# A change to a kernel

A Trainium2 kernel in raw Bass. Each change is traced through the code before it is run; then its result is given, and at the end why.

## The inputs

From the reference program:

~~~python
kernel_name = 'mk_metaformer_d2_conv_nchw2048_r4_70dbf0'
~~~

The reference program's inputs, by name, type and shape:

~~~text
x: float32 [4, 512, 16, 16]
L0_conv_w1: float32 [64, 512]
L0_conv_b1: float32 [64]
L0_conv_w2: float32 [64, 512]
L0_conv_b2: float32 [64]
L0_conv_w3: float32 [512, 512]
L0_conv_b3: float32 [512]
L0_conv_alpha: float32 [1]
L0_ffn_ln_weight: float32 [512]
L0_ffn_router_weight: float32 [512, 16]
L0_ffn_gate_up_proj: float32 [16, 512, 2048]
L0_ffn_down_proj: float32 [16, 1024, 512]
L0_ffn_shared_gate_w: float32 [512, 1024]
L0_ffn_shared_up_w: float32 [512, 1024]
L0_ffn_shared_down_w: float32 [1024, 512]
L1_conv_W: float32 [512, 512, 9, 1]
L1_conv_b: float32 [512]
L1_ffn_w1: float32 [1408, 512]
L1_ffn_w2: float32 [1408, 512]
L1_ffn_w3: float32 [512, 1408]
~~~

## The kernel

This version passes the check below. Parts that the changes do not touch are left out, as marked.

~~~python
from contextlib import ExitStack
import numpy as np
import concourse.bass as bass
from concourse import mybir
from concourse.alu_op_type import AluOpType as ALU
FP32 = mybir.dt.float32
BF16 = mybir.dt.bfloat16
U32 = mybir.dt.uint32
F16 = mybir.dt.float16
F8 = mybir.dt.float8e4
ACT = mybir.ActivationFunctionType
AX = mybir.AxisListType
P = 128
BATCH, C, IMH, IMW = 4, 512, 16, 16
SP = IMH * IMW
TOK = BATCH * SP
NT = TOK // P
KC = C // P
D = 64
EXPERTS, TOPK = 16, 4
FF = 1024
CAP = 320
MAX_ROUNDS = -(-TOK // CAP)
ROUND_SLOTS = EXPERTS * CAP
SLOTS = MAX_ROUNDS * ROUND_SLOTS
UNIT_COLS = -(-CAP // P)
SLOT_COLS = (MAX_ROUNDS * EXPERTS + 1) * UNIT_COLS
NARROW = 2 * P
# ... lines 29 to 33 left out
GROUP = 4
ABS_PARTS = 4
ABS_TILES = 4
FH = FF // P
PIECE = 2048
PIECES = 6
RING = 3
HALF = TOK // 2
DOWN_K = 4
# ... lines 43 to 48 stand in the diff
    v, cols = gu_view(piece), slice(j * 256, (j + 1) * 256)
    return [(v[:, :, 0, :], gate[:, :, cols]), (v[:, :, 1, :], up[:, :, cols])]
def shared_sources(io):
    return (io["sgate"].rearrange("(k p) f -> p k f", p=P), io["sup"].rearrange("(k p) f -> p k f", p=P),
# ... lines 53 to 55 left out
    V, n = nc.vector, out.shape[-1]
# ... lines 57 to 64 left out
def attention_and_routing(nc, io, keep):
    ctx = ExitStack()
    with ctx:
        def sb(name, shape, dt=FP32):
            return ctx.enter_context(nc.sbuf_tensor(name, shape, dt))
        def bank(name):
            return ctx.enter_context(nc.psum_tensor(name, [P, 512], FP32))
        def sem(name):
            return ctx.enter_context(nc.semaphore(name))
        raw = keep["raw"]
        x_cm = raw[:, :, :].rearrange("p a (k t) -> p (a k) t", k=KC // 2)
        x_tm = keep["x_tm"]
        xn_tm = sb("xn_tm", [P, NT, C])
        xn_cm = sb("xn_cm", [P, KC, TOK])
        w12 = sb("w12", [P, KC, 2 * D])
        w3 = sb("w3", [P, KC, C])
        b12 = sb("b12", [D, 2])
        b3 = sb("b3", [P, C])
        part = sb("part", [P, C])
        alpha = sb("alpha", [P, 1])
        lnw = sb("lnw", [P, C])
        router = sb("router", [P, KC, EXPERTS])
# ... lines 87 to 92 left out
        psum_row = sb("psum_row", [P, NT])
        gain = sb("gain", [P, NT])
        prob_t = sb("prob_t", [P, 2, SP])
        stats1 = sb("stats1", [P, NT, 6])
# ... lines 97 to 105 stand in the diff
        top_at = sb("top_at", [P, NT, 8], U32)
        top_at_f = sb("top_at_f", [P, NT, TOPK])
        elog = sb("elog", [P, NT, EXPERTS])
        esum = sb("esum", [P, NT])
        resum = sb("resum", [P, NT])
        etop = sb("etop", [P, NT, TOPK])
        expert_ids = sb("expert_ids", [P, EXPERTS])
        onehot = sb("onehot", [P, TOPK, NT, EXPERTS])
        mask = sb("mask", [P, NT, EXPERTS])
        before = sb("before", [P, NT, EXPERTS])
        totals = sb("totals", [P, NT, EXPERTS])
        run = sb("run", [P, NT + 1, EXPERTS])
        wraps = sb("wraps", [P, MAX_ROUNDS, NT, EXPERTS])
        slot_e = sb("slot_e", [P, NT, EXPERTS])
        base = sb("base", [P, EXPERTS])
        picked = sb("picked", [P, TOPK, NT, EXPERTS])
# ... lines 122 to 124 left out
        room = sb("room", [P, MAX_ROUNDS, EXPERTS])
# ... lines 126 to 132 left out
        ternary, inv_ws = keep["ternary"], keep["inv_ws"]
        ident = keep["ident"]
        aff, slots, rounds = keep["aff"], keep["slots"], keep["rounds"]
        token_ids, narrow, places = keep["token_ids"], keep["narrow"], keep["places"]
# ... lines 137 to 142 left out
        x_in = [sem(f"x_in{n}") for n in range(BATCH)]
# ... lines 144 to 169 left out
        zn_ready = sem("zn_ready")
        zn_turned = sem("zn_turned")
        zn_cm_ready = sem("zn_cm_ready")
        routed = sem("routed")
        shifted_ready = sem("shifted_ready")
# ... lines 175 to 187 stand in the diff
        def _(sp):
            for n in range(BATCH):
                sp.dma_start(x_cm[:, :, n * SP:(n + 1) * SP],
                             io["x"][n].rearrange("(k p) h w -> p k (h w)", p=P)).then_inc(x_in[n], 16)
            sp.wait_ge(w_in, 9 * 16)
            for i, name in enumerate(("f1", "f2", "f3")):
                sp.dma_start(weights[:, i, :].rearrange("p (k m) -> p k m", m=io[name].shape[1]),
                             io[name].rearrange("(k p) m -> p k m", p=P)).then_inc(last_in[i], 16)
            sp.wait_ge(x_turned, NT)
# ... lines 197 to 206 stand in the diff
            pool.memset(ident[:, :], 0.0).then_inc(pool_step, 1)
            pool.memset(ones[:, :], 1.0).then_inc(pool_step, 1)
            pool.wait_ge(pool_step, 2)
            pool.affine_select(out=ident[:, :], in_=ident[:, :], compare_op=ALU.not_equal, fill=1.0,
# ... lines 211 to 213 left out
            pool.iota(expert_ids[:, :], pattern=[[1, EXPERTS]], base=0, channel_multiplier=0,
                      allow_small_or_imprecise_dtypes=True).then_inc(const_ready, 1)
            pool.iota(base[:, :], pattern=[[CAP, EXPERTS]], base=0, channel_multiplier=0,
# ... lines 217 to 228 left out
        def _(act):
# ... lines 230 to 234 left out
            act.dma_start(b3[:, :], io["b3"].rearrange("(a b) -> a b", a=1).to_broadcast([P, C])).then_inc(w_in, 16)
            act.dma_start(alpha[:, :], io["alpha"].rearrange("(a b) -> a b", a=1).to_broadcast([P, 1])).then_inc(w_in, 16)
            act.dma_start(lnw[:, :], io["lnw"].rearrange("(a b) -> a b", a=1).to_broadcast([P, C])).then_inc(w_in, 16)
            act.dma_start(router[:, :, :], io["router"].rearrange("(k p) m -> p k m", p=P)).then_inc(w_in, 16)
            for t in range(NT):
                act.wait_ge(x_turned, t + 1)
                nc.scalar.copy(x_tm[:, t, :], pa[t % 2][:, :]).then_inc(x_kept, 1)
            def xn_copy(t):
                act.wait_ge(xn_turned, t + 1)
                nc.scalar.copy(xn_cm[:, :, t * P:(t + 1) * P],
# ... lines 245 to 258 left out
            def sum_abs(j):
                i, part = divmod(j, ABS_PARTS)
                n = KC * W1 // ABS_PARTS
                if part == 0:
# ... lines 263 to 265 left out
                nc.scalar.activation(abs_w[:, 0:n], weights[:, i, part * n:(part + 1) * n], ACT.Abs,
                                     accum_out=abs_part[:, i, part:part + 1]).then_inc(abs_ready, 1)
# ... lines 268 to 270 left out
            def zn_copy(t):
# ... lines 272 to 274 left out
                nc.scalar.copy(zn_cm[:, t % 2, :, :],
# ... lines 276 to 281 left out
            for s in range(NT):
# ... lines 283 to 294 left out
                nc.scalar.copy(prob_t[:, s % 2, :], pt[:, 0:SP]).then_inc(prob_t_ready, 1)
# ... lines 296 to 309 left out
        def _(pe):
            pe.wait_ge(const_ready, 2)
            for t in range(NT):
                if t % 2 == 0:
                    pe.wait_ge(x_in[t // 2], 16)
                if t >= 2:
                    pe.wait_ge(x_kept, t - 1)
                for k in range(KC):
                    mm = nc.tensor.transpose(pa[t % 2][:, k * P:(k + 1) * P], x_cm[:, k, t * P:(t + 1) * P],
                                             ident[:, :])
                mm.then_inc(x_turned, 1)
            def turn_xn(t):
# ... lines 322 to 324 left out
                for k in range(KC):
                    mm = nc.tensor.transpose(pb[t % 2][:, k * P:(k + 1) * P], xn_tm[:, t, k * P:(k + 1) * P],
                                             ident[:, :])
# ... lines 328 to 370 left out
            def turn_zn(t):
                pe.wait_ge(zn_ready, t + 1)
# ... lines 373 to 424 left out
        def _(dve):
# ... lines 426 to 435 left out
            def normalise(tiles):
# ... lines 437 to 445 left out
                for t in tiles:
                    V.tensor_scalar(xn_tm[:, t, :], x_tm[:, t, :], mv[:, t, 0:1], rstd[:, t:t + 1],
                                    ALU.subtract, ALU.mult).then_inc(xn_ready, 1)
# ... lines 449 to 452 left out
            def add_assembly(s):
# ... lines 454 to 456 left out
                link(V.tensor_tensor(part[:, :], pa[s % 2][:, :], b3[:, :], ALU.add))
                V.scalar_tensor_tensor(x_tm[:, s, :], part[:, :], 0.0, x_tm[:, s, :],
# ... lines 459 to 468 left out
            def make_tokens(tiles):
                t0, t1 = tiles[0], tiles[-1] + 1
                settle()
                for t in tiles:
# ... lines 473 to 475 left out
                for i, t in enumerate(tiles):
                    step(V.tensor_scalar(zn(t), x_tm[:, t, :], mv1[:, t, 0:1], rstd1[:, t:t + 1],
                                         ALU.subtract, ALU.mult))
                    if i:
                        weigh(tiles[i - 1], steps[0] - 1)
                weigh(tiles[-1], steps[0])
            def weigh(t, made):
                dve.wait_ge(dve_step, made)
                V.tensor_tensor(zn(t), zn(t), lnw[:, :], ALU.mult).then_inc(zn_ready, 1)
# ... lines 485 to 492 left out
            for s in range(NT):
# ... lines 494 to 501 left out
                if s == GROUP:
                    dve.wait_ge(abs_summed, 1)
                    link(V.tensor_scalar(inv_ws[:, :], abs_all[:, :], 1.0 / (C * W1), QEPS, ALU.mult, ALU.max))
                    V.reciprocal(w_scale[:, :], inv_ws[:, :]).then_inc(scale_ready, 1)
                    make_tokens(FIRST)
                if s == GROUP + 1:
                    dve.wait_ge(scale_ready, 1)
                    link(V.tensor_scalar(weights[:, 2, :], weights[:, 2, :], w_scale[:, 2:3], ROUND, ALU.mult, ALU.add))
                if s == GROUP + 2:
# ... lines 511 to 517 left out
            link(V.tensor_copy(logits[:, :, :], pe_[:, 0:NT * EXPERTS].rearrange("p (t e) -> p t e", e=EXPERTS)))
# ... lines 519 to 524 left out
            V.tensor_tensor(elog[:, :, :], logits[:, :, :], best.to_broadcast([P, NT, EXPERTS]), ALU.subtract).then_inc(shifted_ready, 1)
            V.tensor_tensor(etop[:, :, :], top[:, :, 0:TOPK], best.to_broadcast([P, NT, TOPK]), ALU.subtract).then_inc(shifted_ready, 1)
            settle()
            link(V.tensor_copy(top_at_f[:, :, :], top_at[:, :, 0:TOPK]))
            for k in range(TOPK):
                step(V.tensor_tensor(onehot[:, k, :, :],
                                     top_at_f[:, :, k:k + 1].to_broadcast([P, NT, EXPERTS]),
                                     expert_ids[:, :].rearrange("p (o e) -> p o e", o=1).to_broadcast([P, NT, EXPERTS]),
# ... lines 533 to 544 left out
            link(V.tensor_copy(totals[:, :, :], ps[:, P:2 * P].rearrange("p (t e) -> p t e", e=EXPERTS)))
            for t in range(NT):
                link(V.tensor_tensor(run[:, t + 1, :], run[:, t, :], totals[:, t, :], ALU.add))
            link(V.tensor_tensor(before[:, :, :], ps[:, 0:P].rearrange("p (t e) -> p t e", e=EXPERTS),
                                 run[:, 0:NT, :], ALU.add))
            step(V.tensor_tensor(slot_e[:, :, :], before[:, :, :],
                                 base[:, :].rearrange("p (o e) -> p o e", o=1).to_broadcast([P, NT, EXPERTS]), ALU.add))
            for r in range(1, MAX_ROUNDS):
                step(V.tensor_scalar(wraps[:, r, :, :], before[:, :, :], float(r * CAP), float(ROUND_SLOTS - CAP),
# ... lines 554 to 563 left out
            for r in range(MAX_ROUNDS):
                step(V.tensor_scalar(room[:, r, :], run[:, NT, :], float(r * CAP + NARROW), None, ALU.is_le))
# ... lines 566 to 569 left out
            for r in range(1, MAX_ROUNDS):
                step(V.tensor_scalar(most2[:, r:r + 1], most[:, :], float(r * CAP), None, ALU.is_gt))
# ... lines 572 to 574 left out
THIRD = CAP - 2 * P
def tiles_of(n):
    return [min(P, n - j * P) for j in range(-(-n // P))]
def experts(nc, io, keep):
    ctx = ExitStack()
    with ctx:
        def sb(name, shape, dt=FP32):
            return ctx.enter_context(nc.sbuf_tensor(name, shape, dt))
        def bank(name):
            return ctx.enter_context(nc.psum_tensor(name, [P, 512], FP32))
        def sem(name):
            return ctx.enter_context(nc.semaphore(name))
        x_tm, ident, rounds, narrow = keep["x_tm"], keep["ident"], keep["rounds"], keep["narrow"]
        aff, slots, token_ids, places = keep["aff"], keep["slots"], keep["token_ids"], keep["places"]
        raw_last = sb("raw_last", [P, PIECE])
        raw = [keep["raw"][:, 0, :], keep["raw"][:, 1, :], raw_last[:, :]]
        w_hi = sb("w_hi", [P, RING, PIECE], F16)
        w_lo = sb("w_lo", [P, RING, PIECE], F16)
        rows = keep["rows"]
        slot_ids = sb("slot_ids", [P, UNIT_COLS], U32)
        lists = sb("lists", [P, SLOT_COLS], U32)
        place16 = sb("place16", [P, SLOT_COLS], F16)
        at_int = sb("at_int", [P, 2, NT * TOPK], U32)
# ... lines 598 to 605 stand in the diff
        h_lo = sb("h_lo", [P, FH, HALF], F16)
        y_sb = sb("y_sb", [P, 3, C])
        third = sb("third", [P, KC, THIRD])
        got = sb("got", [P, BACK_RING, C])
        conv, bias = got[:, 0:KC, :], got[0:1, KC, :]
        conv_hi, conv_lo = keep["conv_hi"], keep["conv_lo"]
        bias_hi, bias_lo = keep["bias_hi"], keep["bias_lo"]
        mv, rstd = keep["scan_mv"], keep["scan_rstd"]
# ... lines 614 to 618 left out
        turn_ps = [gate_ps[0], up_ps[0], gate_ps[1], up_ps[1]]
        third_ps = y_ps[2][:, 0:KC * THIRD].rearrange("p (k n) -> p k n", k=KC)
        raw_in = [sem(f"raw_in{j}") for j in range(RING)]
# ... lines 622 to 628 stand in the diff
        ids_ready = sem("ids_ready")
        rows_in = sem("rows_in")
        rows_turned = sem("rows_turned")
        x_hi_ready = sem("x_hi_ready")
        x_lo_ready = sem("x_lo_ready")
        gu_summed = sem("gu_summed")
# ... lines 635 to 637 left out
        h_ready = sem("h_ready")
# ... lines 639 to 647 left out
        conv_hi_ready = sem("conv_hi_ready")
        dve_step = sem("dve_step2")
        block = ctx.enter_context(nc.Block())
# ... lines 651 to 656 stand in the diff
            return piece.rearrange("p (k c) -> p k c", k=DOWN_K)
        def rounds_of(eng):
            return eng.value_load(rounds[0:1, 0:1], min_val=1, max_val=MAX_ROUNDS)
        @block.sync
        def _(sp):
            def load(U, j, sources):
                slot = j % RING
                sp.wait_ge(split_ready, U * (2 * PIECES) + (2 * j + 2))
                for dst, src in sources:
                    sp.dma_start(dst, src).then_inc(raw_in[slot], 16)
            def pieces(U, gate, up, down, first, last):
                for j in range(first, last):
                    if j < 4:
                        load(U, j, gate_up_piece(raw[j % RING], j, gate, up))
                    else:
# ... lines 672 to 677 stand in the diff
            pieces(0, *shared, 2, PIECES)
            sp.dma_start(conv, io["conv_w"].rearrange("(k p) m -> p k m", p=P)).then_inc(conv_in, 16)
            sp.dma_start(bias, io["conv_b"].rearrange("(a b) -> a b", a=1)).then_inc(conv_in, 16)
            n = rounds_of(sp)
            with sp.Fori(0, n) as r:
# ... lines 683 to 705 stand in the diff
                base = u * CAP
                pool.dma_start(io["slot_y"][bass.ds(base, 2 * P), :].rearrange("(j p) c -> p j c", p=P),
                               y_sb[:, 0:2, :]).then_inc(y_out, 16)
                pool.dma_start(io["slot_y"][bass.ds(base + 2 * P, CAP - 2 * P), :],
                               y_sb[0:CAP - 2 * P, 2, :]).then_inc(y_out, 16)
                pool.wait_ge(y_out, u * 32 + 32)
                pool.sem_inc(y_free, 1)
            def bring_back(source):
                for i in range(NT * TOPK):
                    k, t = divmod(i, NT)
                    if i >= BACK_RING:
                        pool.wait_ge(added, i - BACK_RING + 1)
                    pool.indirect_dma_start(
# ... lines 719 to 724 stand in the diff
            with pool.Fori(0, n * EXPERTS) as u:
                gather(u + 1)
                store(u)
            pool.wait_ge(rows_in, n * (EXPERTS * 48) + 48)
            pool.nop(nofuse=True)
# ... lines 730 to 734 left out
        def _(act):
            S = nc.scalar
            def hi(U, j, part):
                act.wait_ge(raw_in[j % RING], (U * (PIECES // RING) + j // RING) * 32 + 32)
                if j == 0:
                    act.wait_ge(gu_summed, U * FH)
                elif j == 1:
                    act.wait_ge(half_summed, U)
                elif j == 2:
                    act.wait_ge(y_summed, U)
                else:
                    act.wait_ge(gu_summed, U * FH + 2 * (j - 2))
                c = slice(part * PIECE // 2, (part + 1) * PIECE // 2)
                S.mul(w_hi[:, j % RING, c], raw[j % RING][:, c], W_SCALE).then_inc(hi_ready, 1)
            def hidden(U, m, n):
                act.wait_ge(gu_summed, U * FH + m + 1)
                S.activation(gated[:, m % 2, 0:n], gate_ps[m % 2][:, 0:n], ACT.Silu, scale=1.0 / W_SCALE).then_inc(silu_ready, 1)
                act.wait_ge(hid_ready, U * FH + m + 1 + 2)
                S.copy(h_hi[:, m, 0:n], hid[:, m % 2, 0:n]).then_inc(h_hi_ready, 1)
            def turn(i, n):
                for k in range(KC):
                    act.wait_ge(rows_turned, i * KC + k + 1)
                    S.copy(x_hi[:, k, 0:n], turn_ps[k][:, 0:n]).then_inc(x_hi_ready, 1)
            def take(u):
                act.wait_ge(y_summed, u + 2)
                act.wait_ge(y_free, u + 1)
                for j in range(2):
                    S.mul(y_sb[:, j, :], y_ps[j][:, :], 1.0 / W_SCALE)
                S.copy(y_sb[0:THIRD, 2, :], y_ps[3][0:THIRD, :]).then_inc(y_taken, 1)
# ... lines 764 to 795 stand in the diff
            V = nc.vector
            done = [0]
            def step(ins):
# ... lines 799 to 804 left out
            def lo(U, j, part):
                dve.wait_ge(hi_ready, U * (2 * PIECES) + (2 * j + part + 1))
                c = slice(part * PIECE // 2, (part + 1) * PIECE // 2)
                V.scalar_tensor_tensor(w_lo[:, j % RING, c], raw[j % RING][:, c], W_SCALE, w_hi[:, j % RING, c],
                                       ALU.mult, ALU.subtract).then_inc(split_ready, 1)
            def hidden(U, m, n):
                dve.wait_ge(silu_ready, U * FH + m + 1)
                V.scalar_tensor_tensor(hid[:, m % 2, 0:n], up_ps[m % 2][:, 0:n], 1.0 / W_SCALE, gated[:, m % 2, 0:n],
                                       ALU.mult, ALU.mult).then_inc(hid_ready, 1)
                dve.wait_ge(h_hi_ready, U * FH + m + 1)
                V.tensor_tensor(h_lo[:, m, 0:n], hid[:, m % 2, 0:n], h_hi[:, m, 0:n],
                                ALU.subtract).then_inc(h_ready, 1)
            def turn(i, n):
                for k in range(KC):
                    dve.wait_ge(x_hi_ready, i * KC + k + 1)
                    V.tensor_tensor(x_lo[:, k, 0:n], turn_ps[k][:, 0:n], x_hi[:, k, 0:n],
                                    ALU.subtract).then_inc(x_lo_ready, 1)
            def add_shared():
                dve.wait_ge(y_summed, 1)
                for t in range(len(SHARED)):
                    last = V.scalar_tensor_tensor(x_tm[:, t, :], y_ps[t][:, :], 1.0 / W_SCALE, x_tm[:, t, :], ALU.mult, ALU.add)
                last.then_inc(y_taken, 1)
            def unit(U, n, beside):
                for j in range(4):
                    for part in range(2):
                        hidden(U, 2 * j + part, n)
                        beside(2 * j + part)
                        lo(U, j + 2, part)
# ... lines 833 to 843 left out
            def find_places():
# ... lines 845 to 847 left out
                link(V.tensor_scalar(at[:, 1, :], at[:, 0, :], 1.0 / CAP, 0.5 / CAP - 0.5, ALU.mult, ALU.add))
                link(V.tensor_scalar(at[:, 1, :], at[:, 1, :], ROUND, None, ALU.add))
                link(V.tensor_scalar(at[:, 1, :], at[:, 1, :], -ROUND, None, ALU.add))
                link(V.scalar_tensor_tensor(at[:, 0, :], at[:, 1, :], float(UNIT_COLS * P - CAP), at[:, 0, :],
# ... lines 852 to 856 left out
            def mark(first, last):
                for i in range(first, last):
                    V.tensor_scalar(at_row[:, i, :], place16[:, 0:P], at[:, 0, i:i + 1], None, ALU.is_equal)
                    ins = V.tensor_scalar(at_col[:, i, :], place16[:, :], at[:, 1, i:i + 1],
                                          token_ids[:, i // TOPK:i // TOPK + 1], ALU.is_equal, ALU.mult)
                ins.then_inc(placed, 1)
# ... lines 863 to 868 stand in the diff
            dve.sem_inc(split_ready, 2 * RING)
            dve.sem_inc(hid_ready, 2)
            for j, part in FIRST_HALVES:
                if (j, part) == (1, 0):
                    turn(0, HALF)
                lo(0, j, part)
            find_places()
            mark(0, MARK)
            unit(0, HALF, beside_first)
            dve.wait_ge(conv_hi_ready, 2)
            link(V.tensor_tensor(conv, conv, conv_hi[:, :, :], ALU.subtract))
# ... lines 880 to 897 stand in the diff
            dve.wait_ge(added, NT * TOPK)
            for t in range(len(SHARED)):
                step(V.bn_stats(st[:, t, :], x_tm[:, t, :]))
            for j in range(len(SHARED)):
                t = len(SHARED) + j
                dve.wait_ge(y_summed, last + (j + 1))
# ... lines 904 to 907 left out
                step(V.bn_aggr(mv[:, t, :], st[:, t, :]))
            dve.wait_ge(dve_step, done[0])
            rsqrt(nc, link, rstd[:, :], mv[:, :, 1], 1.0, LN_C_EPS, scratch)
# ... lines 911 to 920 stand in the diff
                T.matmul(out, hi_a, lo_b, start=False, stop=False, **flags)
                return T.matmul(out, lo_a, hi_b, start=False, stop=last, **flags)
            def add_third(m, hi_w, lo_w):
                c = slice(2 * P, CAP)
                for o in range(KC):
                    oc = slice(o * P, (o + 1) * P)
                    mm = three(third_ps[:, o, :], hi_w[:, m % DOWN_K, oc], lo_w[:, m % DOWN_K, oc], h_hi[:, m, c], h_lo[:, m, c],
                               m == 0 and o == 0, m == FH - 1, skip_group_check=True)
                return mm
            def sum_lists(part):
                pe.wait_ge(placed, part + 1)
                for i in range(part * MARK, (part + 1) * MARK):
                    mm = T.matmul(y_ps[3][:, 0:SLOT_COLS], at_row[:, i, :], at_col[:, i, :], start=(i == 0),
# ... lines 934 to 940 stand in the diff
                    pe.wait_ge(split_ready, U * (2 * PIECES) + 2 * (j + 1 + RING))
                    hi_w, lo_w = gu_view(w_hi[:, j % RING, :]), gu_view(w_lo[:, j % RING, :])
                    for i in range(2):
                        m = 2 * j + i
                        pe.wait_ge(hid_ready, U * FH + m + 1)
                        for g, ps in enumerate((gate_ps[i], up_ps[i])):
                            for k in range(KC):
                                c = slice(i * P, (i + 1) * P)
                                mm = three(ps[:, 0:n], hi_w[:, k, g, c], lo_w[:, k, g, c], x_hi[:, k, 0:n], x_lo[:, k, 0:n],
                                           k == 0, k == KC - 1)
                        mm.then_inc(gu_summed, 1)
                        if beside:
                            beside(m)
                for d in range(2):
                    j = 4 + d
                    pe.wait_ge(split_ready, U * (2 * PIECES) + 2 * (j + 1 + RING))
                    if d == 0 and not (isinstance(U, int) and U == 0):
                        pe.wait_ge(y_taken, U)
                    elif d == 0:
# ... lines 960 to 1017 stand in the diff
    with ctx:
        def sb(name, shape, dt=FP32):
            return ctx.enter_context(nc.sbuf_tensor(name, shape, dt))
        def bank(name):
            return ctx.enter_context(nc.psum_tensor(name, [P, 512], FP32))
        def sem(name):
            return ctx.enter_context(nc.semaphore(name))
        x_tm, ident, state = keep["x_tm"], keep["ident"], keep["state"]
        conv_hi, conv_lo = keep["conv_hi"], keep["conv_lo"]
        bias_hi, bias_lo = keep["bias_hi"], keep["bias_lo"]
        mv, rstd = keep["scan_mv"], keep["scan_rstd"]
        ones_row = sb("ones_row", [1, SIDE], F16)
        low_row = sb("low_row", [1, SIDE], F16)
        row_hi = sb("row_hi", [P, KC, SIDE], F16)
        row_hi_low = sb("row_hi_low", [P, KC, SIDE], F16)
        row_lo = sb("row_lo", [P, KC, SIDE], F16)
        xc = sb("xc", [P, NT, C])
        step_ps = [[bank(f"step_ps{a}{b}") for b in range(2)] for a in range(2)]
        turn_ps = [bank(f"turn2_ps{a}") for a in range(4)]
# ... lines 1037 to 1060 left out
        def _(act):
            S = nc.scalar
            for t in range(NT):
                n, h = t // 2, (t % 2) * IMH // 2
                act.wait_ge(xc_turned, t + 1)
                S.copy(state[:, h:h + IMH // 2, :, n, :].rearrange("p h k w -> p k h w"),
                       turn_ps[t % 4][:, :].rearrange("p (k h w) -> p k h w", k=KC, w=IMW)).then_inc(state_ready, 1)
            def low(s):
                for g in range(2):
                    k = slice(2 * g, 2 * g + 2)
                    act.wait_ge(hi_made, 2 * s + g + 3)
                    act.nop(nofuse=True)
                    S.mul(row_hi_low[:, k, :], row_hi[:, k, :], 1.0 / LOW_SCALE).then_inc(hi_low_made, 1)
# ... lines 1074 to 1076 left out
        def _(pe):
            T = nc.tensor
            for t in range(NT):
# ... lines 1080 to 1082 left out
                for k in range(KC):
                    mm = T.transpose(turn_ps[t % 4][:, k * P:(k + 1) * P], xc[:, t, k * P:(k + 1) * P], ident[:, :])
                mm.then_inc(xc_turned, 1)
            pe.wait_ge(ones_ready, 2)
            def one(s, new, parity):
                def out(m):
                    return step_ps[parity][m // 2][:, (m % 2) * SIDE:(m % 2 + 1) * SIDE]
                def products(weights, row, k, m, **flags):
                    return T.matmul(out(m), weights[:, k, m * P:(m + 1) * P], row[:, k, :], skip_group_check=True,
                                    start=False, **flags)
                pe.wait_ge(added, 2 * s + 1)
                for m in range(KC):
                    T.matmul(out(m), bias_hi[:, m * P:(m + 1) * P], ones_row[:, :], start=(m % 2 == 0), stop=False,
                             skip_group_check=True)
                    T.matmul(out(m), bias_lo[:, m * P:(m + 1) * P], low_row[:, :], start=False, stop=False,
# ... lines 1098 to 1120 left out
        def _(dve):
            V = nc.vector
            dve.sem_inc(added, 3)
            def centre(t):
                V.tensor_scalar(xc[:, t, :], x_tm[:, t, :], mv[:, t, 0:1], rstd[:, t:t + 1],
                                ALU.subtract, ALU.mult).then_inc(xc_ready, 1)
# ... lines 1127 to 1129 left out
            def chunks(new, g):
                k = slice(2 * g, 2 * g + 2)
                row = state[:, new, k, :, :].rearrange("p k n w -> p k (n w)") if isinstance(new, int) else \
                    state[:, bass.ds(new, 1), k, :, :].rearrange("p o k n w -> p (o k) (n w)")
                return k, row
            for g in range(2):
# ... lines 1136 to 1138 left out
                V.tensor_tensor(row_lo[:, k, :], row, row_hi[:, k, :], ALU.subtract).then_inc(lo_made, 1)
            def one(s, new, parity):
# ... lines 1141 to 1145 left out
                for g in range(2):
# ... lines 1147 to 1149 left out
                    dve.nop(nofuse=True)
                    add(g, row_hi[:, k, :]).then_inc(hi_made, 1)
                for g in range(2):
                    k, row = chunks(new, g)
                    dve.wait_ge(hi_made, 2 * s + 4)
                    dve.nop(nofuse=True)
                    add(g, None).then_inc(added, 1)
                for g in range(2):
                    k, row = chunks(new, g)
                    dve.wait_ge(added, 2 * s + g + 4)
                    dve.nop(nofuse=True)
                    V.tensor_tensor(row_lo[:, k, :], row, row_hi[:, k, :], ALU.subtract).then_inc(lo_made, 1)
            steps(dve, one)
def ternary_ffn(nc, io, keep):
    ctx = ExitStack()
    with ctx:
        def sb(name, shape, dt=FP32):
            return ctx.enter_context(nc.sbuf_tensor(name, shape, dt))
        def bank(name):
            return ctx.enter_context(nc.psum_tensor(name, [P, 512], FP32))
        def sem(name):
            return ctx.enter_context(nc.semaphore(name))
        x_tm, ident, state = keep["x_tm"], keep["ident"], keep["state"]
# ... lines 1173 to 1197 left out
        z_ready = [sem("z_even_ready"), sem("z_odd_ready")]
# ... lines 1199 to 1203 left out
        gu_summed = sem("gu3_summed")
        silu_ready = sem("silu3_ready")
        h_ready = sem("h3_ready")
# ... lines 1207 to 1238 left out
        def _(sp):
            for n in range(BATCH):
                sp.wait_ge(out_ready, 2 * n + 2)
                sp.dma_start(io["out"][n].rearrange("(k p) h w -> p k (h w)", p=P),
                             out_cm[:, :, n * SP:(n + 1) * SP]).then_inc(out_sent, 16)
            sp.wait_ge(out_sent, 16 * BATCH)
        @block.gpsimd
        def _(pool):
            pool.wait_ge(rstd_ready, 1)
            for t in range(1, NT, 2):
                nc.gpsimd.tensor_scalar(z[:, t, :], x_tm[:, t, :], col(RSTD, t), col(SHIFT, t),
                                        ALU.mult, ALU.add).then_inc(z_ready[1], 1)
# ... lines 1251 to 1253 left out
        def _(act):
            S = nc.scalar
# ... lines 1256 to 1259 left out
            S.copy(ident_b[:, :], ident[:, :]).then_inc(ident_ready, 1)
            act.wait_ge(rstd_ready, 1)
            for t in range(0, NT, 2):
                S.activation(z[:, t, :], x_tm[:, t, :], ACT.Identity, bias=col(SHIFT, t),
                             scale=col(RSTD, t)).then_inc(z_ready[0], 1)
            act.wait_ge(q_scale_ready, 1)
            for t in ACT_ZR:
                S.activation(z[:, t, :], z[:, t, :], ACT.Copy, bias=ROUND, scale=col(Q, t)).then_inc(zr_ready[0], 1)
            def q_copy(t):
                act.wait_ge(q_turned, t + 1)
                S.copy(q_cm[:, t, :, :], half(ht_ps[t % 2]).rearrange("p (k m) -> p k m", k=KC)).then_inc(q_cm_ready, 1)
            def square(t):
                act.wait_ge(h_ready, 3 * t + 3)
                if t:
                    act.wait_ge(hsq_ready, t)
                S.activation(hsq[:, :], h[:, t % 4, :], ACT.Square, accum_out=col(HSS, t)).then_inc(hsq_ready, 1)
            def h_round(t):
                act.wait_ge(hscale_ready, t // 2 + 1)
                S.activation(h[:, t % 4, :], h[:, t % 4, :], ACT.Copy, bias=ROUND, scale=col(HQ, t)).then_inc(hr_ready, 1)
            def h_copy(t):
# ... lines 1280 to 1282 left out
                S.copy(h_cm[:, t % 2, 0:8, :], half(ht_ps[0], 1024).rearrange("p (k m) -> p k m", k=8)).then_inc(h_cm_ready, 1)
                S.copy(h_cm[:, t % 2, 8:W3, :], half(ht_ps[1], 384).rearrange("p (k m) -> p k m", k=3)).then_inc(h_cm_ready, 1)
            def out_copy(t):
                act.wait_ge(x4_turned, t + 1)
                S.copy(out_cm[:, :, t * P:(t + 1) * P], x_ps[:, :].rearrange("p (k m) -> p k m", k=KC)).then_inc(out_ready, 1)
            q_copy(0)
            q_copy(1)
            for t in range(NT):
                for i, (c, n) in enumerate(PARTS):
                    g = 3 * t + i
                    act.wait_ge(gu_summed, g + 1)
                    if g >= 2:
                        act.wait_ge(h_ready, g - 1)
# ... lines 1296 to 1322 left out
        def _(pe):
            T = nc.tensor
# ... lines 1325 to 1359 left out
            def turn_out(t):
# ... lines 1361 to 1363 left out
                for k in range(KC):
                    mm = T.transpose(x_ps[:, k * P:(k + 1) * P], x_tm[:, t, k * P:(k + 1) * P], ident[:, :])
# ... lines 1366 to 1368 left out
            for t in range(NT):
                pe.wait_ge(q_cm_ready, t + 1)
                for i, (c, n) in enumerate(PARTS):
                    g = 3 * t + i
                    if g >= 2:
                        pe.wait_ge(h_ready, g - 1)
                    for w, ps in ((w1, gu_ps[2 * (g % 2)]), (w2, gu_ps[2 * (g % 2) + 1])):
                        for k in range(KC):
                            mm = T.matmul(ps[:, 0:n], q_cm[:, t, k, :], w[:, k, c:c + n],
                                          start=(k == 0), stop=(k == KC - 1))
                    mm.then_inc(gu_summed, 1)
                    if t % 2 and t >= 3 and i == 0:
                        turn_h(t - 3)
                for j in TURN_AFTER.get(t, ()):
# ... lines 1383 to 1400 left out
        def _(dve):
# ... lines 1402 to 1420 left out
            def z_max(t):
                dve.wait_ge(z_ready[t % 2], t // 2 + 1)
                step(V.tensor_reduce(col(ZMAX, t), z[:, t, :], AX.X, ALU.max, apply_absolute_value=True))
            def q_scales(part):
                t0, t1 = part * HALF_TILES, (part + 1) * HALF_TILES
# ... lines 1426 to 1436 left out
            def h_max(t):
                dve.wait_ge(h_ready, 3 * t + 3)
# ... lines 1439 to 1470 left out
            for t in range(NT):
                for i, (c, n) in enumerate(PARTS):
                    g = 3 * t + i
                    dve.wait_ge(silu_ready, g + 1)
                    V.scalar_tensor_tensor(h[:, t % 4, c:c + n], gu_ps[2 * (g % 2) + 1][:, 0:n], col(U_SCALE, t),
                                           silu[:, g % 2, 0:n], ALU.mult, ALU.mult).then_inc(h_ready, 1)
# ... lines 1477 to 1480 left out
                for j in QUANT_AFTER.get(t, ()):
# ... lines 1482 to 1497 left out
def program(nc, io):
    with ExitStack() as ctx:
        def sb(name, shape, dt=FP32):
            return ctx.enter_context(nc.sbuf_tensor(name, shape, dt))
        keep = {
            "x_tm": sb("x_tm", [P, NT, C]),
            "ident": sb("ident", [P, P]),
            "aff": sb("aff", [P, NT, TOPK]),
            "slots": sb("slots", [P, NT, TOPK], U32),
            "rounds": sb("rounds", [P, 1], U32),
# ... lines 1508 to 1514 stand in the diff
        }
        attention_and_routing(nc, io, keep)
        keep["conv_hi"] = sb("conv_hi", [P, KC, C], F16)
        keep["conv_lo"] = sb("conv_lo", [P, KC, C], F16)
        keep["bias_hi"] = sb("bias_hi", [1, C], F16)
        keep["bias_lo"] = sb("bias_lo", [1, C], F16)
        keep["scan_mv"] = sb("scan_mv", [P, NT, 2])
        keep["scan_rstd"] = sb("scan_rstd", [P, NT])
        experts(nc, io, keep)
        keep["state"] = sb("state", [P, IMH, KC, BATCH, IMW])
        scan(nc, io, keep)
        ternary_ffn(nc, io, keep)
def kernel(**inputs):
# ... lines 1528 to 1531 left out
    host = {
        "x": a["x"],
        "w1t": a["L0_conv_w1"].T, "w2t": a["L0_conv_w2"].T, "w3t": a["L0_conv_w3"].T,
        "b1": a["L0_conv_b1"], "b2": a["L0_conv_b2"], "b3": a["L0_conv_b3"], "alpha": a["L0_conv_alpha"],
        "lnw": a["L0_ffn_ln_weight"], "router": a["L0_ffn_router_weight"],
        "gate_up": a["L0_ffn_gate_up_proj"], "down": a["L0_ffn_down_proj"],
        "sgate": a["L0_ffn_shared_gate_w"], "sup": a["L0_ffn_shared_up_w"], "sdown": a["L0_ffn_shared_down_w"],
        "conv_w": a["L1_conv_W"][:, :, 4, 0].T, "conv_b": a["L1_conv_b"],
        "f1": a["L1_ffn_w1"].T, "f2": a["L1_ffn_w2"].T, "f3": a["L1_ffn_w3"].T,
# ... lines 1541 to 1547 stand in the diff
    r = run_bass_kernel_spmd(nc, [{f"in_{k}": v for k, v in host.items()}], core_ids=[0])
    return r.results[0]["out"]
~~~

## The check

Each version is built for the chip and then run in the instruction-level simulator with its race detector on. The run must end, and the outputs must be finite and agree with the reference within bounds. A version can fail by a data race, a semaphore race, a deadlock, NaN or inf, wrong values, a read of memory that it has not written, or a refusal by the build. The simulator fills memory that was never written with NaN and refuses most reads of bytes that still belong to an earlier tile.

## Change 1, to the kernel above

~~~diff
--- before.py
+++ after.py
@@ -43,6 +43,7 @@
 LOW_SCALE = 256.0
 W_SCALE = 64.0
 BACK_RING = 8
+Z_RING = 4
 def gu_view(piece):
     return piece.rearrange("p (k g c) -> p k g c", k=KC, g=2)
 def gate_up_piece(piece, j, gate, up):
@@ -97,9 +98,8 @@
         mv1 = sb("mv1", [P, NT, 2])
         rstd1 = sb("rstd1", [P, NT])
         scratch = sb("scratch", [P, 2 * GROUP])
-        zn_first = keep["rows"]
-        zn_rest = sb("zn_rest", [P, NT - GROUP, C])
-        abs_w = zn_rest[:, 0:2, :].rearrange("p t c -> p (t c)").bitcast(BF16)
+        rows = keep["rows"]
+        abs_w = rows[:, GROUP:GROUP + 2, :].rearrange("p t c -> p (t c)").bitcast(BF16)
         zn_cm = sb("zn_cm", [P, 2, KC, P])
         logits = sb("logits", [P, NT, EXPERTS])
         top = sb("top", [P, NT, 8])
@@ -175,13 +175,12 @@
         elog_ready = sem("elog_ready")
         mask_ready = sem("mask_ready")
         counted = sem("counted")
-        zn_out = sem("zn_out")
         first_in = sem("first_in")
         dve_step = sem("dve_step")
         block = ctx.enter_context(nc.Block())
         FIRST, REST = range(GROUP), range(GROUP, NT)
         def zn(t):
-            return zn_first[:, t, :] if t < GROUP else zn_rest[:, t - GROUP, :]
+            return rows[:, t, :]
         def zn_bank(t):
             return pg if t < GROUP else (pa[0], pa[1], pb[0], pt)[t - GROUP]
         @block.sync
@@ -197,10 +196,6 @@
             for j in range(2):
                 for dst, src in gate_up_piece(raw[:, j, :], j, *shared_sources(io)[0:2]):
                     sp.dma_start(dst, src).then_inc(first_in, 16)
-            for t in range(NT):
-                sp.wait_ge(zn_ready, t + 1)
-                sp.dma_start(io["tokens"][t * P:(t + 1) * P, :], zn(t)).then_inc(zn_out, 16)
-            sp.wait_ge(zn_out, 16 * NT)
             sp.wait_ge(first_in, 4 * 16)
         @block.gpsimd
         def _(pool):
@@ -598,8 +593,10 @@
         at = sb("at", [P, 2, NT * TOPK])
         at_row = sb("at_row", [P, NT * TOPK, P], F16)
         at_col = sb("at_col", [P, NT * TOPK, SLOT_COLS], F16)
-        x_hi = sb("x_hi", [P, KC, HALF], F16)
-        x_lo = sb("x_lo", [P, KC, HALF], F16)
+        z16 = sb("z16", [P, Z_RING, 2, C], F16)
+        rows16 = sb("rows16", [P, UNIT_COLS, 2 * C], F16)
+        x16 = sb("x16", [P, 2 * KC, HALF], F16)
+        x_hi, x_lo = x16[:, 0:KC, :], x16[:, KC:2 * KC, :]
         gated = sb("gated", [P, 2, HALF])
         hid = sb("hid", [P, 2, HALF])
         h_hi = sb("h_hi", [P, FH, HALF], F16)
@@ -622,7 +619,10 @@
         hi_ready = sem("hi_ready")
         split_ready = sem("split_ready")
         half_summed = sem("half_summed")
-        shared_in = sem("shared_in")
+        z_hi_ready = sem("z_hi_ready")
+        z_ready = sem("z_ready")
+        tokens_out = sem("tokens_out")
+        x_in = sem("x_in")
         listed = sem("listed")
         placed = sem("placed")
         list_summed = sem("list_summed")
@@ -651,6 +651,7 @@
         ROUTED = tiles_of(CAP)
         SHARED = tiles_of(HALF)
         MARKS = 4
+        SPLIT_BESIDE = {3: (0, 1), 4: (2, 3), 5: (4, 5), 6: (6, 7)}
         MARK = NT * TOPK // MARKS
         FIRST_HALVES = [(j, part) for j in range(2) for part in range(2)]
         def down_view(piece):
@@ -672,6 +673,8 @@
                         v = down_view(raw[j % RING])
                         k = (j - 4) * DOWN_K
                         load(U, j, [(v[:, 0:2, :], down[:, k:k + 2, :]), (v[:, 2:4, :], down[:, k + 2:k + 4, :])])
+            def turn_rows(j, source, w):
+                sp.dma_start(x16[:, :, j * P:j * P + w], source, transpose=True).then_inc(x_in, 16)
             shared = shared_sources(io)
             for j in range(2):
                 sp.sem_inc(raw_in[j], 32)
@@ -683,23 +686,33 @@
                 with sp.Fori(0, EXPERTS) as e:
                     gu = io["gate_up"][bass.ds(e, 1), :, :].rearrange("o (k p) f -> p (o k) f", p=P)
                     dn = io["down"][bass.ds(e, 1), :, :].rearrange("o (k p) c -> p (o k) c", p=P)
-                    pieces(r * EXPERTS + e + 1, gu[:, :, 0:FF], gu[:, :, FF:2 * FF], dn, 0, PIECES)
+                    U = r * EXPERTS + e + 1
+                    sources = (gu[:, :, 0:FF], gu[:, :, FF:2 * FF], dn)
+                    pieces(U, *sources, 0, RING)
+                    sp.wait_ge(gu_summed, U * FH)
+                    sp.wait_ge(rows_in, U * (16 * len(ROUTED)))
+                    sp.nop(nofuse=True)
+                    for j, w in enumerate(ROUTED):
+                        turn_rows(j, rows16[0:w, j, :], w)
+                    pieces(U, *sources, RING, PIECES)
             last = n * EXPERTS + 1
             pieces(last, *shared, 0, RING)
-            sp.wait_ge(rows_turned, (last + 1) * KC)
-            sp.dma_start(rows[:, :, :], io["tokens"][HALF:TOK, :].rearrange("(j p) c -> p j c", p=P)).then_inc(shared_in, 16)
+            sp.wait_ge(gu_summed, last * FH)
+            sp.nop(nofuse=True)
+            for j, w in enumerate(SHARED):
+                turn_rows(j, io["tokens"][HALF + j * P:HALF + (j + 1) * P, :], w)
             pieces(last, *shared, RING, PIECES)
         @block.gpsimd
         def _(pool):
             def gather(u):
-                pool.wait_ge(rows_turned, (u + 1) * KC)
+                pool.wait_ge(x_in, u * (16 * len(ROUTED)))
                 pool.nop(nofuse=True)
                 nc.gpsimd.tensor_copy(slot_ids[:, :], lists[:, bass.ds(u * UNIT_COLS, UNIT_COLS)]).then_inc(ids_ready, 1)
                 pool.wait_ge(ids_ready, u + 1)
                 pool.nop(nofuse=True)
                 for j, w in enumerate(ROUTED):
                     pool.indirect_dma_start(
-                        out=rows[0:w, j, :], out_offset=None, in_=io["tokens"],
+                        out=rows16[0:w, j, :], out_offset=None, in_=io["tokens"],
                         in_offset=bass.IndirectOffsetOnAxis(ap=slot_ids[0:w, j:j + 1], axis=0)).then_inc(rows_in, 16)
             def store(u):
                 pool.wait_ge(y_taken, u + 2)
@@ -719,6 +732,11 @@
                         out=got[:, i % BACK_RING, :], out_offset=None, in_=source,
                         in_offset=bass.IndirectOffsetOnAxis(ap=slots[:, t, k:k + 1], axis=0)).then_inc(got_in[i % BACK_RING], 16)
             pool.sem_inc(y_free, 1)
+            for t in range(NT):
+                pool.wait_ge(z_ready, t + 1)
+                pool.dma_start(io["tokens"][t * P:(t + 1) * P, :],
+                               z16[:, t % Z_RING, :, :].rearrange("p h c -> p (h c)")).then_inc(tokens_out, 16)
+            pool.wait_ge(tokens_out, 16 * NT)
             pool.wait_ge(listed, 1)
             gather(0)
             n = rounds_of(pool)
@@ -764,32 +782,35 @@
             def take_third(u):
                 act.wait_ge(third_summed, u + 1)
                 S.mul(third[:, :, :], third_ps, 1.0 / W_SCALE).then_inc(third_ready, 1)
-            def unit(U, n):
+            def z_high(t):
+                if t >= Z_RING:
+                    act.wait_ge(tokens_out, 16 * (t - Z_RING + 1))
+                S.copy(z16[:, t % Z_RING, 0, :], rows[:, t, :]).then_inc(z_hi_ready, 1)
+            def unit(U, n, beside=None):
                 for j in range(4):
                     for part in range(2):
                         hidden(U, 2 * j + part, n)
                         hi(U, j + 2, part)
+                        if beside:
+                            beside(2 * j + part)
             for j, part in FIRST_HALVES:
                 if (j, part) == (1, 0):
                     turn(0, HALF)
                 hi(0, j, part)
-            unit(0, HALF)
+            unit(0, HALF, lambda m: [z_high(t) for t in SPLIT_BESIDE.get(m, ())])
             act.wait_ge(conv_in, 32)
             S.copy(conv_hi[:, :, :], conv).then_inc(conv_hi_ready, 1)
             S.copy(bias_hi[:, :], bias).then_inc(conv_hi_ready, 1)
-            turn(1, CAP)
             for j, part in FIRST_HALVES:
                 hi(1, j, part)
             n = rounds_of(act)
             with act.Fori(0, n * EXPERTS) as u:
                 unit(u + 1, CAP)
-                turn(u + 2, CAP)
                 take_third(u)
                 for j, part in FIRST_HALVES:
                     hi(u + 2, j, part)
                 take(u)
             last = n * EXPERTS + 1
-            turn(last + 1, HALF)
             unit(last, HALF)
         @block.vector
         def _(dve):
@@ -863,6 +884,10 @@
             def beside_first(m):
                 if m < MARKS - 1:
                     mark((m + 1) * MARK, (m + 2) * MARK)
+                for t in SPLIT_BESIDE.get(m, ()):
+                    dve.wait_ge(z_hi_ready, t + 1)
+                    V.tensor_tensor(z16[:, t % Z_RING, 1, :], rows[:, t, :], z16[:, t % Z_RING, 0, :],
+                                    ALU.subtract).then_inc(z_ready, 1)
                 if m == MARKS:
                     dve.wait_ge(list_summed, 1)
                     V.tensor_copy(lists[:, :], y_ps[3][:, 0:SLOT_COLS]).then_inc(listed, 1)
@@ -880,18 +905,15 @@
             link(V.tensor_tensor(bias, bias, bias_hi[:, :], ALU.subtract))
             V.tensor_scalar(conv_lo[:, :, :], conv, LOW_SCALE, None, ALU.mult)
             V.tensor_scalar(bias_lo[:, :], bias, LOW_SCALE, None, ALU.mult)
-            turn(1, CAP)
             for j, part in FIRST_HALVES:
                 lo(1, j, part)
             add_shared()
             n = rounds_of(dve)
             with dve.Fori(0, n * EXPERTS) as u:
                 unit(u + 1, CAP, lambda m: None)
-                turn(u + 2, CAP)
                 for j, part in FIRST_HALVES:
                     lo(u + 2, j, part)
             last = n * EXPERTS + 1
-            turn(last + 1, HALF)
             unit(last, HALF, beside_last)
             for i in range(3 * (FH - 1), NT * TOPK):
                 add_back(i)
@@ -911,10 +933,10 @@
         @block.tensor
         def _(pe):
             T = nc.tensor
-            def turn(tiles):
+            def turn_first():
                 for k in range(KC):
-                    for j, w in enumerate(tiles):
-                        mm = T.transpose(turn_ps[k][:, j * P:j * P + w], rows[0:w, j, k * P:(k + 1) * P], ident[0:w, 0:w])
+                    for j in range(len(SHARED)):
+                        mm = T.transpose(turn_ps[k][:, j * P:(j + 1) * P], rows[:, j, k * P:(k + 1) * P], ident[:, :])
                     mm.then_inc(rows_turned, 1)
             def three(out, hi_a, lo_a, hi_b, lo_b, first, last, **flags):
                 T.matmul(out, hi_a, hi_b, start=first, stop=False, **flags)
@@ -934,7 +956,7 @@
                                   stop=(i == NT * TOPK - 1))
                 if part == MARKS - 1:
                     mm.then_inc(list_summed, 1)
-            def unit(U, tiles, next_rows, beside=None):
+            def unit(U, tiles, beside=None, last_unit=False):
                 n = sum(tiles)
                 wide = tiles[-1] < P
                 for j in range(4):
@@ -960,58 +982,50 @@
                         pe.wait_ge(listed, 1)
                     hi_w, lo_w = down_view(w_hi[:, j % RING, :]), down_view(w_lo[:, j % RING, :])
                     steps = [(k, i) for k in range(DOWN_K) for i in range(len(tiles)) if tiles[i] == P]
-                    if d == 1 and next_rows and not (isinstance(U, int) and U == 0):
+                    if d == 1 and not last_unit and not (isinstance(U, int) and U == 0):
                         if wide:
                             for m in range(DOWN_K, FH):
                                 mm = add_third(m, hi_w, lo_w)
                             mm.then_inc(third_summed, 1)
                         else:
                             pe.sem_inc(third_summed, 1)
-                    if d == 1 and not next_rows:
+                    if d == 1 and last_unit:
                         steps = [(k, i) for i in range(len(tiles)) for k in range(DOWN_K)]
                         pe.wait_ge(h_ready, U * FH + FH)
                     for k, i in steps:
                         m, w = d * DOWN_K + k, tiles[i]
                         c = slice(i * P, i * P + w)
-                        if i == 0 and (d == 0 or next_rows):
+                        if i == 0 and not (d == 1 and last_unit):
                             pe.wait_ge(h_ready, U * FH + m + 1)
                         mm = three(y_ps[i][0:w, :], h_hi[:, m, c], h_lo[:, m, c], hi_w[:, k, :], lo_w[:, k, :],
                                    m == 0, m == FH - 1)
                         if wide and d == 0 and i == 1:
                             mm = add_third(m, hi_w, lo_w)
-                        if k == DOWN_K - 1 and d == 1 and not next_rows:
+                        if k == DOWN_K - 1 and d == 1 and last_unit:
                             mm.then_inc(y_summed, 1)
                     if d == 0:
                         mm.then_inc(half_summed, 1)
-                        pe.wait_ge(h_ready, U * FH + FH)
-                        if next_rows:
-                            pe.wait_ge(*next_rows)
-                            turn(ROUTED)
-                    elif next_rows:
+                    elif not last_unit:
                         if wide:
                             pe.wait_ge(third_ready, U)
                             pe.nop(nofuse=True)
                             for o in range(KC):
                                 mm = T.transpose(y_ps[3][0:THIRD, o * P:(o + 1) * P], third[:, o, :], ident[:, :])
                         mm.then_inc(y_summed, 1)
-            turn(SHARED)
+            turn_first()
             pe.wait_ge(x_lo_ready, KC)
-            unit(0, SHARED, (rows_in, 16 * len(ROUTED)), lambda m: sum_lists(m - 1) if 1 <= m <= MARKS else None)
+            unit(0, SHARED, lambda m: sum_lists(m - 1) if 1 <= m <= MARKS else None)
             n = rounds_of(pe)
             with pe.Fori(0, n * EXPERTS) as u:
-                pe.wait_ge(x_lo_ready, (u + 2) * KC)
+                pe.wait_ge(x_in, (u + 1) * (16 * len(ROUTED)))
                 few = pe.value_load(narrow[0:1, bass.ds(u, 1)], min_val=0, max_val=1)
-                next_rows = (rows_in, (u + 2) * (16 * len(ROUTED)))
                 with pe.If(few > 0):
-                    unit(u + 1, tiles_of(NARROW), next_rows)
+                    unit(u + 1, tiles_of(NARROW))
                 with pe.Else():
-                    unit(u + 1, ROUTED, next_rows)
+                    unit(u + 1, ROUTED)
             last = n * EXPERTS + 1
-            pe.wait_ge(x_lo_ready, (last + 1) * KC)
-            pe.wait_ge(shared_in, 16)
-            turn(SHARED)
-            pe.wait_ge(x_lo_ready, (last + 2) * KC)
-            unit(last, SHARED, None)
+            pe.wait_ge(x_in, n * (EXPERTS * 16 * len(ROUTED)) + 16 * len(SHARED))
+            unit(last, SHARED, last_unit=True)
 SIDE = BATCH * IMW
 def scan(nc, io, keep):
     ctx = ExitStack()
@@ -1508,7 +1522,7 @@
             "narrow": sb("narrow", [P, MAX_ROUNDS * EXPERTS], U32),
             "token_ids": sb("token_ids", [P, NT]),
             "places": sb("places", [P, SLOT_COLS]),
-            "rows": sb("rows", [P, GROUP, C]),
+            "rows": sb("rows", [P, NT, C]),
             "raw": sb("raw", [P, 2, PIECE]),
             "ternary": sb("ternary", [P, 3, KC * W1], F8),
             "inv_ws": sb("inv_ws", [P, 3]),
@@ -1541,7 +1555,7 @@
     }
     host = {k: np.ascontiguousarray(v) for k, v in host.items()}
     io = {k: nc.dram_tensor(f"in_{k}", v.shape, FP32, kind="ExternalInput").ap() for k, v in host.items()}
-    io["tokens"] = nc.dram_tensor("tokens", (TOK, C), FP32, kind="Internal").ap()
+    io["tokens"] = nc.dram_tensor("tokens", (TOK, 2 * C), F16, kind="Internal").ap()
     io["slot_y"] = nc.dram_tensor("slot_y", (SLOTS, C), FP32, kind="Internal").ap()
     io["out"] = nc.dram_tensor("out", a["x"].shape, FP32, kind="ExternalOutput").ap()
     program(nc, io)
~~~

### Trace

1. Hunks in order.
- `Z_RING = 4` is added.
- In attention, `zn_first`/`zn_rest` become one `rows`, and `abs_w` moves to `rows[:, 4:6]`.
- `zn_out` and the sync stores of `tokens` go.
- In experts, `z16`, `rows16` and `x16` are new; `x_hi`/`x_lo` become views of `x16`.
- Semaphores `z_hi_ready`, `z_ready`, `tokens_out`, `x_in` replace `shared_in`.
- Sync gains transposing DMAs into `x16`; GpSimd gathers into `rows16` and stores `z16` to `tokens`.
- ScalarE gains `z_high`, VectorE the low half; both lose the later `turn` calls.
- TensorE keeps only `turn_first`, loses a `h_ready` wait, and waits on `x_in`.
- `keep["rows"]` doubles; `tokens` becomes fp16 of width 2C.

2. Attention. Do `abs_w` and the tokens still share what they shared? `abs_w` overlaid `zn_rest[:, 0:2]`, which were tokens 4 and 5; it now overlays `rows[:, 4:6]`, the same tokens. Removing the stores removes readers only. Sync keeps `wait_ge(first_in, 4 * 16)`, and no printed line waits on `zn_out`. VectorE writes all eight `rows` tiles before the experts block. No new conflict there.

3. Space. Attention gains 8 KiB of `rows` and drops 8 KiB of `zn_rest`. Experts grows by 8 (`rows`) + 8 (`z16`, 4·2·512·2) + 6 (`rows16`, 3·1024·2) = 22 KiB. A rough sum of the shapes visible in experts, with W1 about 1408, is near 200 KiB of about 208. Some declarations are left out, so the total cannot be formed exactly; the visible ones fit.

4. Transpose operands. `x16[:, :, j * P:j * P + w]` is [128, 8, w] and the source is [w, 1024] in fp16. Input column k·128+p goes to partition p, block k, so blocks 0–3 are the high halves and 4–7 the low halves, matching the views. Widths are 128, 128, 64, all multiples of 16; column offsets are multiples of 256 bytes; the issuer is sync and the destination SBUF. These meet the transpose limits in the Trainium skill's "DMA: Bandwidth & Descriptors". All transposes are on one queue, so its two-stream corruption does not arise. What the builder says of the three-dimensional destination is not printed.

5. Can a transpose overwrite `x16` in use? For unit 1, sync waits `gu_summed` at 8 (unit 0 has read x), then `rows_in` at 48 (gather 0 whole), then adds 48 to `x_in`. TensorE waits `x_in` at 48 for u = 0. `gather(1)` waits `x_in` at 48 before touching `rows16` or `slot_ids`. A middle trip, U = 8: `gu_summed` 64, `rows_in` 384, `x_in` 384. At the end, sync waits `gu_summed` last·8, adds 4·16 = 64, and TensorE waits n·768 + 64. Every one of these waits needs the full sum of everything issued so far, so no partial mix can satisfy it.

6. Does the removed `pe.wait_ge(h_ready, U * FH + FH)` leave a gap? With d = 1, `add_third` for m = 4..7 reads `h_hi` and `h_lo` before the loop reaches its per-m wait. The remaining wait is `split_ready` at U·12 + 2·(5+1+3) = U·12 + 18, where 6 is the initial credit, so all twelve `lo` of unit U are needed. The last, `lo(U, 5, 1)`, follows `hidden(U, 7, n)` on VectorE, whose `h_lo` write comes earlier in that strict FIFO; that write itself waited for `h_hi_ready`. Closed by `lo(U, j + 2, part)` standing after `hidden` in VectorE's `unit`.

7. Gate and up banks between units. The later row transposes into `turn_ps` are gone, so unit U's first matmul follows unit U−1 directly. `hid_ready` at U·8 + 1, less the credit of 2, means hidden 6 of unit U−1 is done, which read bank pair 0. m = 1 needs hidden 7. Closed by `pe.wait_ge(hid_ready, U * FH + m + 1)`.

8. Deadlock in unit 0? ScalarE at m = 3 runs `hidden`, `hi(3, 1)`, then `z_high(0)`, `z_high(1)`. VectorE's `beside(3)` waits `z_hi_ready` at 1 and 2. `hi(3, 1)` needs raw piece 3, whose slot was freed by piece 0's `lo`, long past. At m = 6, `hi(5, 0)` needs piece 2 split, done at m = 0 and 1. GpSimd issues stores as `z_ready` climbs to 8, waits `tokens_out` at 128, then `listed`, which VectorE raises at m = 4. No cycle.

9. The store ring. GpSimd runs `pool.wait_ge(z_ready, t + 1)` then `pool.dma_start(... z16[:, t % Z_RING ...]).then_inc(tokens_out, 16)`, with no wait on `tokens_out` between stores. VectorE makes `z_ready` 1 and 2 at m = 3, and 3 and 4 at m = 4. Stores 0, 1, 2 and 3 can therefore all be in flight, all incrementing one semaphore.

10. What does ScalarE wait for before reusing slot 0? At m = 5, t = 4: `act.wait_ge(tokens_out, 16 * (t - Z_RING + 1))`, which is 16. Up to 64 may be arriving from four stores. Does 16 mean that store 0 has finished reading `z16[:, 0]`? Sixteen engines finish independently; "DMA: Bandwidth & Descriptors" warns that with two transfers in flight on one semaphore, another transfer's completions can fill the count. Some of store 0's engines plus some of store 1's reach 16. Nothing on GpSimd orders store 1 after store 0, and issue order on that queue is not completion order. The waits for t = 5, 6, 7 at 32, 48, 64 are in the same state.

11. Does another wait close it? `z_high(4)` follows `hidden(0, 5)` and `hi(3+2...)`, whose waits are `gu_summed`, `hid_ready` and `raw_in`; none depends on a token store. The full wait `pool.wait_ge(tokens_out, 16 * NT)` stands on GpSimd after all eight stores, so it protects the gathers but not the ring. By contrast the printed rings `raw_in[slot]` and `got_in[i % BACK_RING]` keep one semaphore per slot. The question in step 10 stays open in the code.

12. Later token reads: gathers follow the full 128, and sync's final read of `tokens` follows through `rows_in`, `x_in` and `gu_summed`. Ordered.

13. Weighing. The one fault found is the `tokens_out` wait at 16, 32, 48 and 64, which increments from different stores in flight can meet. It arises in unit 0, before any gather. Its consequence would be a `z16` overwrite under a running store, but the wait itself is what is ambiguous. The forecast is a semaphore race; the lesser risks are the space total and the builder's view of the transpose's destination.

Verdict before the run: it fails with a semaphore race (chance of passing: 14 in 100).

### Result

The version failed with a semaphore race.

~~~text
SemaphoreRace: Activation (I-1618) waits for semaphore $150 tokens_out >= 16, which can be met by Pool (I-1203) (incremented it to 16) and also by Pool (I-1209) (incremented it to 64): on hardware the wait may pass after either.
~~~

## Trying a fix

Steps 9 to 11 of the trace found this. The Activation wait is z_high's for t = 4, tokens_out >= 16; Pool I-1203, reaching 16, is likely store 0, and I-1209, reaching 64, likely store 3. Each ring slot needs its own count.

~~~diff
--- before.py
+++ after.py
@@ -622,5 +622,5 @@
         z_hi_ready = sem("z_hi_ready")
         z_ready = sem("z_ready")
-        tokens_out = sem("tokens_out")
+        tokens_out = [sem(f"tokens_out{j}") for j in range(Z_RING)]
         x_in = sem("x_in")
         listed = sem("listed")
@@ -736,6 +736,7 @@
                 pool.wait_ge(z_ready, t + 1)
                 pool.dma_start(io["tokens"][t * P:(t + 1) * P, :],
-                               z16[:, t % Z_RING, :, :].rearrange("p h c -> p (h c)")).then_inc(tokens_out, 16)
-            pool.wait_ge(tokens_out, 16 * NT)
+                               z16[:, t % Z_RING, :, :].rearrange("p h c -> p (h c)")).then_inc(tokens_out[t % Z_RING], 16)
+            for j in range(Z_RING):
+                pool.wait_ge(tokens_out[j], 16 * (NT // Z_RING))
             pool.wait_ge(listed, 1)
             gather(0)
@@ -785,5 +786,5 @@
             def z_high(t):
                 if t >= Z_RING:
-                    act.wait_ge(tokens_out, 16 * (t - Z_RING + 1))
+                    act.wait_ge(tokens_out[t % Z_RING], 16 * (t // Z_RING))
                 S.copy(z16[:, t % Z_RING, 0, :], rows[:, t, :]).then_inc(z_hi_ready, 1)
             def unit(U, n, beside=None):
~~~

For t = 4 to 7 the wait is 16 on the slot's own semaphore. Only store t - 4 can supply it: store t needs z_ready, hence z_high(t), hence this wait. Pool then needs 32 on each of the four slots, the same eight stores before the gathers. Three more semaphores are used and no SBUF. The main risk is a second fault later in the run, in the transposes or gathers, that the first one hid. Chance of passing: 80 in 100.

The patched version passed the check.

The run confirms that the race is gone and that no second fault shows under the check; the patched version was not run on a chip. The patch cures the fault: each of ScalarE's reuse waits counts one store alone. Four stores may still be in flight, so nothing of the change is given up. The printed lines show no other place to mend.

## Why change 1 failed

The rule is that the engines of a DMA finish independently, so another transfer's completions can fill a count smaller than the full sum of those in flight, and one semaphore per in-flight slot avoids this. It comes from the Trainium skill's "DMA: Bandwidth & Descriptors". Before the change no slot was reused: each token tile had its own place, and `zn_out` was waited on only for its full 16 · NT.

A chip could be harmed: ScalarE may overwrite `z16[:, 0]` while store 0 still reads it, sending wrong token rows to `tokens`. Not run.

The trace in hindsight. The forecast of the trace was right, and steps 9 to 11 decided it. Step 10's remark on t = 5, 6 and 7 holds too: `z_high(4)`, `z_high(5)` and `z_high(6)` each let one more store out before the next wait, so the count can reach 80, 96 and 112 at the waits for 32, 48 and 64. One detail is false: step 11 puts `hi(3+2...)` before `z_high(4)`, but at m = 5 the loop's j is 2 and the call is `hi(4, 1)`; its waits are still `raw_in` and `gu_summed`, so the conclusion stands. Step 3 rested partly on left-out declarations; the patched version keeps those buffers, so space is settled. Step 4's doubt about the destination shape is settled too, since the patched version leaves `turn_rows` alone.

To carry over. When a ring of buffers is drained by DMAs issued without waiting for one another, check that each slot's reuse wait has its own semaphore, or needs the full sum of every store that can be out by then; a smaller count over a shared semaphore does not say which store finished.
